# A change to a kernel

A Trainium2 kernel in raw Bass. Each change is traced through the code before it is run; then its result is given, and at the end why.

## The inputs

From the reference program:

~~~python
kernel_name = 'mk_conv_preact_d4_conv_nchw512_r2_907f02'
~~~

The reference program's inputs, by name, type and shape:

~~~text
x: float32 [16, 256, 32, 32]
L0_conv_w: float32 [256, 256]
L0_conv_bias: float32 [256]
L1_conv_w_v: float32 [32, 32, 8]
L1_conv_w1: float32 [16, 32, 8]
L1_conv_gn_gamma: float32 [128]
L1_conv_gn_beta: float32 [128]
L1_conv_w2: float32 [18, 16]
L1_conv_b2: float32 [18]
L2_conv_dw_w: float32 [256, 1, 3, 3]
L2_conv_dw_b: float32 [256]
L2_conv_bn1_g: float32 [256]
L2_conv_bn1_b: float32 [256]
L2_conv_bn1_m: float32 [256]
L2_conv_bn1_v: float32 [256]
L2_conv_pw_w: float32 [256, 256, 1, 1]
L2_conv_pw_b: float32 [256]
L2_conv_bn2_g: float32 [256]
L2_conv_bn2_b: float32 [256]
L2_conv_bn2_m: float32 [256]
L2_conv_bn2_v: float32 [256]
L3_conv_dw_w: float32 [256, 1, 3, 3]
L3_conv_dw_b: float32 [256]
L3_conv_ln_g: float32 [256]
L3_conv_ln_b: float32 [256]
L3_conv_off_w: float32 [256, 288]
L3_conv_off_b: float32 [288]
L3_conv_mask_w: float32 [256, 144]
L3_conv_mask_b: float32 [144]
L3_conv_in_w: float32 [256, 256]
L3_conv_in_b: float32 [256]
L3_conv_out_w: float32 [256, 256]
L3_conv_out_b: float32 [256]
~~~

## The kernel

This version passes the check below. Parts that the changes do not touch are left out, as marked.

~~~python
from contextlib import ExitStack
import concourse.bass as bass
import numpy as np
from concourse import mybir
F32 = mybir.dt.float32
I32 = mybir.dt.int32
ALU = mybir.AluOpType
ACT = mybir.ActivationFunctionType
AX = mybir.AxisListType
P = 128
B, C, H, W = 16, 256, 32, 32
K = C // P
N = H * W
HALF = N // 2
HR = H // 2
TILES = N // P
TR = P // W
GN_EPS, LN_EPS, BN_EPS = 1e-5, 1e-5, 1e-5
DW_THRESH, PW_THRESH = 4.0, 0.001
TAPS = 9
G = 16
CG = C // G
OM = G * 3 * TAPS
R = 4
D = 2 * R + 1
PADW = W + 2 * R
PADH = H + 2 * R
ROWF = PADW * CG
IMGR = TR + 2 * R
PIX = P
CORNERS = 4
PE_SUMMED = 4
COLS = {}
_at = 0
for _name, _n in (("q_bias", K), ("dw2_b", K), ("bn1_g", K), ("bn1_b", K), ("bn1_m", K), ("bn1_v", K),
                  ("pw_b", K), ("bn2_g", K), ("bn2_b", K), ("bn2_m", K), ("bn2_v", K), ("dw3_b", K),
                  ("ln_g", K), ("ln_b", K), ("out_b", K), ("t_gamma", 1), ("t_beta", 1),
                  ("dw2", K * TAPS), ("dw3", K * TAPS), ("b2", K * TAPS)):
    COLS[_name] = (_at, _n)
    _at += _n
NCOLS = _at
WTS = {}
_at = 0
for _name, _n in (("w0", C), ("wv", C), ("w1", P), ("pw", C), ("in_w", C), ("om_w", OM), ("out_w", C)):
    WTS[_name] = (_at, _n)
    _at += _n
NWTS = _at
CST = {}
_at = 0
for _name, _n in (("ident", P), ("group8", P), ("mean256", P), ("code", G * TAPS), ("group_of", G * TAPS),
                  ("group_iota", G), ("pixel_xy", TILES * 2), ("corner", CORNERS), ("minus_d", D),
                  ("grid", OM), ("half", 2), ("eps", 1)):
    CST[_name] = (_at, _n)
    _at += _n
NCST = _at
def build(nc, x_in, weights_in, w2x_in, cols_in, rows_in, consts_in, out, batches=B, layers=4):
    ctx = ExitStack()
    with ctx:
        def sb(name, shape, dt=F32):
            return ctx.enter_context(nc.sbuf_tensor(name, shape, dt))
        def sem(name):
            return ctx.enter_context(nc.semaphore(name))
        def dram(name, shape):
            return nc.dram_tensor(name, shape, F32, kind="Internal").ap()
        img_dram = dram("img_dram", [G * PADH * PADW, CG])
        om_dram = dram("om_dram", [G, TILES, PIX, 3 * TAPS])
        samp_dram = dram("samp_dram", [G, TILES, PIX, CG])
        wts = sb("wts", [P, K, NWTS])
        w2x = sb("w2x", [P, K, TAPS, P])
        cols = sb("cols", [P, NCOLS])
        rows = sb("rows", [P, C + OM])
        cst = sb("cst", [P, NCST])
        x = sb("x", [P, K, N])
        img = sb("img", [P, IMGR * ROWF])
        tb = sb("tb", [P, PIX, 3 * TAPS])
        hatx = sb("hatx", [P, D, TAPS, PIX])
        haty = sb("haty", [P, 2, TAPS, PIX])
        wy = sb("wy", [P, TAPS, PIX])
        prod = sb("prod", [P, 3, TAPS, PIX])
        tapped = sb("tapped", [P, 2, PIX * CG])
        om = sb("om", [P, TILES, OM])
        big = sb("big", [P, TILES, C])
        stats = sb("stats", [P, K, 2, 6])
        small = sb("small", [P, 64])
        keys = sb("keys", [P, TILES, G * TAPS])
        mout = sb("mout", [P, TILES, G * TAPS])
        onehot = sb("onehot", [P, G * TAPS])
        junk = sb("junk", [P, G * TAPS])
        rs = sb("rs", [P, 96])
        idx4 = sb("idx4", [P, CORNERS], I32)
        fli = sb("fli", [P, 2], I32)
        gat = sb("gat", [P, CORNERS, CG])
        gmix = sb("gmix", [P, G, CG])
        runs = sb("runs", [P, 2 * TILES + 2])
        runs_i = sb("runs_i", [1, TILES + 1], I32)
        flat = hatx[:, :, :, :].rearrange("p d t n -> p (d t n)")
        q = flat[:, 0:K * N].rearrange("p (k n) -> p k n", k=K)
        e = flat[:, K * N:K * N + K * C].rearrange("p (k n) -> p k n", k=K)
        et = flat[:, K * N + K * C:K * N + 2 * K * C].rearrange("p (k n) -> p k n", k=K)
        late = K * N + 2 * K * C
        xvp_n = K * (H + 2) * (W + 2)
        xvp = flat[:, late:late + xvp_n].rearrange("p (k h w) -> p k h w", k=K, h=H + 2)
        tr = flat[:, late + xvp_n:late + xvp_n + N]
        late = late + xvp_n + N
        acc = flat[:, late:late + K * N].rearrange("p (k n) -> p k n", k=K)
        pwm = flat[:, late + K * N:late + K * N + K * C].rearrange("p (k n) -> p k n", k=K)
        assert late + K * N + K * C <= D * TAPS * PIX
        tmp = tapped[:, 0, :].rearrange("p (b n) -> p b n", b=4)
        qT = big
        samp = big[:, :, :].rearrange("p t c -> p (t c)")
        flag = tapped[:, 1, 0:TILES * G * TAPS].rearrange("p (t m) -> p t m", t=TILES)
        xp = img[:, 0:xvp_n].rearrange("p (k h w) -> p k h w", k=K, h=H + 2)
        def cst_(name):
            a, n = CST[name]
            return cst[:, a:a + n]
        def col(name, i=0, n=1):
            return cols[:, COLS[name][0] + i:COLS[name][0] + i + n]
        def wt(name, k, a=0, n=None):
            s, m = WTS[name]
            return wts[:, k, s + a:s + a + (m if n is None else n)]
        ident = cst_("ident")
        ps = ctx.enter_context(nc.psum_tensor("ps", [P, 8, 512], F32))
        s_load = sem("s_weights_loaded")
        s_x = sem("s_x_loaded")
        s_stored = sem("s_x_stored")
        s_zero = sem("s_border_zeroed")
        s_zeroed_dram = sem("s_dram_border_zeroed")
        s_xpz = sem("s_xp_border_zeroed")
        s_gz = sem("s_samp_zeroed")
        s_vset = sem("s_vector_setup")
        s_gset = sem("s_pool_setup")
        s_v = sem("s_vector_chain")
        s_a = sem("s_scalar_chain")
        s_gstat = sem("s_channel_stats")
        s_gsum = sem("s_group_stats")
        s_var = sem("s_group_variance")
        s_rstd = sem("s_group_rstd")
        s_norm = sem("s_normed")
        s_q = sem("s_q_psum")
        s_qs = sem("s_q_sbuf")
        s_qt = sem("s_qT_psum")
        s_qtv = sem("s_qT_sbuf_by_vector")
        s_qta = sem("s_qT_sbuf_by_scalar")
        s_sc = sem("s_scores_psum")
        s_mx = sem("s_score_max")
        s_e = sem("s_exp_scores")
        s_et = sem("s_eT_psum")
        s_ets = sem("s_eT_sbuf")
        s_att = sem("s_attention_psum")
        s_t1 = sem("s_t_psum")
        s_tsc = sem("s_t_scale")
        s_tr = sem("s_t_relu")
        s_xv = sem("s_xv_psum")
        s_xvs = sem("s_xv_sbuf")
        s_xvz = sem("s_xv_border_zeroed")
        s_w = sem("s_kernel_psum")
        s_wu = sem("s_kernel_used")
        s_dw = sem("s_depthwise_done")
        s_h = sem("s_h_relu")
        s_pwm = sem("s_pruned_pointwise_weights")
        s_pw = sem("s_pointwise_psum")
        s_h2 = sem("s_h2_relu")
        s_flat = sem("s_normed_unbordered")
        s_xpr = sem("s_xproj_psum")
        s_xprs = sem("s_xproj_sbuf")
        s_imgw = sem("s_img_in_dram")
        s_dw3 = sem("s_depthwise3_done")
        s_mean = sem("s_ln_mean_psum")
        s_cent = sem("s_ln_centered")
        s_sq = sem("s_ln_squared")
        s_lvar = sem("s_ln_var_psum")
        s_sd = sem("s_ln_sd")
        s_xhat = sem("s_ln_normed")
        s_gelu = sem("s_gelu")
        s_om = sem("s_om_psum")
        s_oms = sem("s_om_sbuf")
        s_msub = sem("s_mask_minus_max")
        s_mexp = sem("s_mask_exp")
        s_omr = sem("s_om_final")
        s_omw = sem("s_om_in_dram")
        s_tb = sem("s_om_by_group_loaded")
        s_img = sem("s_img_by_group_loaded")
        s_cnt = sem("s_sparse_counts")
        s_cntr = sem("s_sparse_count_max")
        s_runs = sem("s_sparse_runs")
        s_hx = sem("s_hat_x")
        s_hy = sem("s_hat_y")
        s_wyd = sem("s_wy")
        s_prod = sem("s_hat_products")
        s_wd = sem("s_tap_weight_psum")
        s_tap = sem("s_tapped_for_sum")
        s_tapv = sem("s_tap_weight_used")
        s_vacc = sem("s_vector_sum")
        s_vmul = sem("s_vector_tap")
        s_psum = sem("s_tensor_sum")
        s_samp = sem("s_sampled")
        s_sampw = sem("s_sampled_in_dram")
        s_sampp = sem("s_sampled_by_pixel")
        s_rv = sem("s_sparse_chain")
        s_idx = sem("s_sparse_indices")
        s_gat = sem("s_sparse_gathered")
        s_mixed = sem("s_sparse_added")
        s_oT = sem("s_outT_psum")
        s_oTs = sem("s_outT_sbuf")
        s_fin = sem("s_out_psum")
        s_xdone = sem("s_x_final")
        N_LOAD = 5
        block = ctx.enter_context(nc.Block())
        def bank(b, n=512, at=0):
            return ps[:, b, at:at + n]
        def rows_of(t3, k, half):
            return t3[:, k, 1 + half * HR:1 + (half + 1) * HR, 1:1 + W]
        def shifted(t3, k, i, j, r0=0, nr=H):
            return t3[:, k, r0 + i:r0 + i + nr, j:j + W]
        @block.sync
        def _(sp):
            sp.dma_start(wts[:, :, :], weights_in.rearrange("k p n -> p k n")).then_inc(s_load, 16)
            sp.dma_start(w2x[:, :, :, :].rearrange("p k t n -> p (k t n)"), w2x_in).then_inc(s_load, 16)
            sp.dma_start(cols[:, :], cols_in).then_inc(s_load, 16)
            sp.dma_start(rows[:, :], rows_in).then_inc(s_load, 16)
            sp.dma_start(cst[:, :], consts_in).then_inc(s_load, 16)
            sp.wait_ge(s_zero, 1)
            sp.dma_start(img_dram.rearrange("(p n) c -> p (n c)", p=P), img[:, 0:G * PADH * PADW * CG // P])\
                .then_inc(s_zeroed_dram, 16)
            sp.wait_ge(s_zeroed_dram, 16)
            with sp.Fori(0, batches) as n:
                sp.wait_ge(s_stored, n * 16)
                sp.dma_start(x[:, :, :], x_in[bass.ds(n, 1)].rearrange("o (k p) n -> p (o k) n", p=P))\
                    .then_inc(s_x, 16)
                if layers > 3:
                    grouped = img_dram.rearrange("(g y x) c -> y x g c", g=G, y=PADH)
                    for t in range(TILES):
                        sp.wait_ge(s_xprs, n * TILES + t + 1)
                        for r in range(TR):
                            y = R + t * TR + r
                            sp.dma_start(grouped[y, R:R + W], big[r * W:(r + 1) * W, t, :].rearrange(
                                "p (g c) -> p g c", g=G)).then_inc(s_imgw, 16)
                    sp.wait_ge(s_imgw, (n + 1) * 16 * TILES * TR)
                    sp.wait_ge(s_dw3, n * 2 + 2)
                    gs = img_dram.rearrange("(g y x) c -> g (y x c)", g=G, y=PADH)
                    for g in range(G):
                        src = bass.AP(gs.tensor, g * PADH * ROWF, [[TR * ROWF, TILES], [1, IMGR * ROWF]])
                        sp.dma_start(img[g * TILES:(g + 1) * TILES, :], src).then_inc(s_img, 16)
                    sp.wait_ge(s_omr, n + 1)
                    for t in range(TILES):
                        sp.dma_start(om_dram[:, t].rearrange("g n m -> n g m"),
                                     om[:, t, :].rearrange("p (g m) -> p g m", g=G)).then_inc(s_omw, 16)
                    sp.wait_ge(s_omw, (n + 1) * 16 * TILES)
                    sp.dma_start(tb[:, :, :].rearrange("p n m -> p (n m)"),
                                 om_dram.rearrange("g t n m -> (g t) (n m)")).then_inc(s_tb, 16)
                    sp.wait_ge(s_samp, n + 1)
                    sp.dma_start(samp_dram.rearrange("g t n c -> (g t) (n c)"), samp).then_inc(s_sampw, 16)
                    sp.wait_ge(s_sampw, (n + 1) * 16)
                    for t in range(TILES):
                        sp.dma_start(big[:, t, :].rearrange("p (g c) -> p g c", g=G),
                                     samp_dram[:, t].rearrange("g n c -> n g c")).then_inc(s_sampp, 16)
                sp.wait_ge(s_xdone, n + 1)
                sp.dma_start(out[bass.ds(n, 1)].rearrange("o (k p) n -> p (o k) n", p=P), x[:, :, :])\
                    .then_inc(s_stored, 16)
            sp.wait_ge(s_stored, 16 * batches)
        @block.tensor
        def _(pe):
            pe.wait_ge(s_load, 16 * N_LOAD)
            def group_stats(j, c):
                pe.wait_ge(s_gstat, j)
                pe.matmul(bank(7, c), cst_("group8"), small[:, 0:c], start=True, stop=True).then_inc(s_gsum, 1)
            with pe.Fori(0, batches) as n:
                stat0 = n * (5 if layers > 1 else 1) if layers < 4 else n * 5
                if layers in (1, 2, 3):
                    stat0 = n * {1: 1, 2: 3, 3: 4}[layers]
                group_stats(stat0 + 1, 4)
                pe.wait_ge(s_norm, n * layers + 1)
                for m in range(K):
                    for h in range(2):
                        for k in range(K):
                            mm = pe.matmul(bank(2 * m + h), wt("w0", k, m * P, P), rows_of(xp, k, h),
                                           start=(k == 0), stop=(k == K - 1))
                        mm.then_inc(s_q, 1)
                pe.wait_ge(s_qs, n * 4 + 4)
                for j in range(4):
                    for t in (2 * j, 2 * j + 1):
                        for m in range(K):
                            mm = pe.transpose(bank(j, P, (t % 2) * C + m * P), q[:, m, t * P:(t + 1) * P], ident)
                    mm.then_inc(s_qt, 1)
                pe.wait_ge(s_qtv, n * 2 + 2)
                pe.wait_ge(s_qta, n * 2 + 2)
                for m in range(K):
                    for t in range(TILES):
                        mm = pe.matmul(bank(4, C, m * C), qT[:, t, m * P:(m + 1) * P], qT[:, t, :],
                                       start=(t == 0), stop=(t == TILES - 1))
                mm.then_inc(s_sc, 1)
                pe.wait_ge(s_e, n * 2 + 2)
                for d in range(K):
                    for m in range(K):
# ... lines 295 to 366 left out
                    def weight(dy, d):
                        u = n * (D * D) + dy * D + d
                        pe.wait_ge(s_prod, u + 1)
                        if d >= 2:
                            pe.wait_ge(s_tapv, u - 1)
                        for p in range(TAPS):
                            mm = pe.matmul(bank(4 + d % 2, PIX), ident, prod[:, d % 3, p, :],
                                           start=(p == 0), stop=(p == TAPS - 1))
                        mm.then_inc(s_wd, 1)
# ... lines 376 to 401 left out
        def _(ve):
# ... lines 403 to 424 left out
            with ve.Fori(0, batches) as n:
                per = VLINKS[layers]
                def link(ins):
                    chain["k"] += 1
                    ins.then_inc(s_v, 1)
                    ve.wait_ge(s_v, n * per + chain["k"])
# ... lines 431 to 450 left out
                def group_norm(stat):
                    mean = moments(lambda k, h: x[:, k, h * HALF:(h + 1) * HALF], K, stat)
                    for k in range(K):
                        last = vec.tensor_scalar(xp[:, k, 1:1 + H, 1:1 + W], x[:, k, :].rearrange("p (h w) -> p h w", h=H),
                                                 mean[:, k:k + 1], small[:, 28 + k:29 + k], ALU.subtract, ALU.mult)
                    last.then_inc(s_norm, 1)
# ... lines 457 to 537 left out
                if layers > 3:
# ... lines 539 to 564 left out
                    red = junk[:, 0:TILES * G]
                    wide = red.rearrange("p (a o) -> p a o", o=1).broadcast_to([P, TILES * G, TAPS])
                    link(vec.tensor_reduce(red, mask, AX.X, ALU.max))
                    vec.tensor_tensor(mask, mask, wide, ALU.subtract).then_inc(s_msub, 1)
# ... lines 569 to 580 left out
                    vec.tensor_tensor(mask, mask, m3, ALU.subtract).then_inc(s_omr, 1)
                    code = cst_("code").rearrange("p (o m) -> p o m", o=1).broadcast_to([P, TILES, G * TAPS])
                    link(vec.tensor_tensor(keys[:, :, :], flag[:, :, :], code, ALU.mult))
                    vec.tensor_reduce(runs[:, 0:TILES], flag[:, :, :], AX.X, ALU.add).then_inc(s_cnt, 1)
# ... lines 585 to 587 left out
                    for t in range(TILES):
                        prev = runs[:, base:base + 1] if t == 0 else runs[:, TILES + t - 1:TILES + t]
                        link(vec.tensor_tensor(runs[:, TILES + t:TILES + t + 1], prev, runs[:, TILES + t:TILES + t + 1], ALU.add))
                    vec.tensor_copy(runs_i[0:1, 0:1], runs[0:1, base:base + 1])
                    vec.tensor_copy(runs_i[0:1, 1:TILES + 1], runs[0:1, TILES:2 * TILES]).then_inc(s_runs, 1)
                    ve.wait_ge(s_runs, n + 1)
                    link(vec.tensor_copy(runs[:, base:base + 1], runs[:, 2 * TILES - 1:2 * TILES]))
                    ve.wait_ge(s_img, (n + 1) * 16 * G)
                    ve.wait_ge(s_gz, n + 1)
                    imgv = img[:, :].rearrange("p (y x) -> p y x", y=IMGR)
                    spread = [TR, W, CG]
                    with ve.Fori(0, D) as dy:
                        for d in range(D):
                            u = n * (D * D) + dy * D + d
                            ve.wait_ge(s_wd, u + 1)
                            wtap = bank(4 + d % 2, PIX).rearrange("p (r x o) -> p r x o", r=TR, o=1)\
                                .broadcast_to([P] + spread)
                            src = imgv[:, bass.ds(dy, TR), d * CG:(d + W) * CG].rearrange("p r (x c) -> p r x c", c=CG)
                            if d < PE_SUMMED:
                                v = (n * D + dy) * PE_SUMMED + d
                                if d >= 2:
                                    ve.wait_ge(s_psum, v - 1)
                                else:
                                    ve.wait_ge(s_psum, (n * D + dy) * PE_SUMMED)
                                dst = tapped[:, d % 2, :].rearrange("p (r x c) -> p r x c", r=TR, c=CG)
                                vec.tensor_tensor(dst, wtap, src, ALU.mult).then_inc(s_tap, 1)
                                ve.wait_ge(s_tap, v + 1)
                                vec.memset(small[0:1, 63:64], 0.0).then_inc(s_tapv, 1)
                            else:
                                for b in range(2):
                                    rr = slice(b * TR // 2, (b + 1) * TR // 2)
                                    v2 = ((n * D + dy) * (D - PE_SUMMED) + d - PE_SUMMED) * 2 + b
                                    dst = ps[:, 6:8, :].rearrange("p b n -> p (b n)")
                                    ins = vec.tensor_tensor(dst.rearrange("p (r x c) -> p r x c", r=TR // 2, c=CG),
                                                            wtap[:, rr], src[:, rr], ALU.mult)
                                    ins.then_inc(s_vmul, 1)
                                    ve.wait_ge(s_vmul, v2 + 1)
                                    o = samp[:, b * 1024:(b + 1) * 1024]
                                    last = vec.tensor_tensor(o, o, dst, ALU.add)
                                    last.then_inc(s_vacc, 1)
                                    ve.wait_ge(s_vacc, v2 + 1)
                                vec.memset(small[0:1, 63:64], 0.0).then_inc(s_tapv, 1)
                    ve.wait_ge(s_psum, (n + 1) * D * PE_SUMMED)
                    vec.tensor_tensor(samp, samp, ps[:, 0:4, :].rearrange("p b n -> p (b n)"), ALU.add)\
                        .then_inc(s_samp, 1)
                    ve.wait_ge(s_sampp, (n + 1) * 16 * TILES)
                    with ve.Fori(0, TILES) as t:
                        first = ve.value_load(runs_i[0:1, bass.ds(t, 1)], min_val=0, max_val=1 << 20)
                        end = ve.value_load(runs_i[0:1, bass.ds(t + 1, 1)], min_val=0, max_val=1 << 20)
                        omt = om[:, bass.ds(t, 1), :].rearrange("p o (g c m) -> p (o g) c m", g=G, c=3)
                        key = keys[:, bass.ds(t, 1), :].rearrange("p o m -> p (o m)")
                        mo = mout[:, bass.ds(t, 1), :].rearrange("p o m -> p (o m)")
                        g3 = lambda ap: ap.rearrange("p (g m) -> p g m", g=G)
                        with ve.Fori(first, end) as it:
                            rk = {"k": 0}
                            def rlink(ins):
                                rk["k"] += 1
                                ins.then_inc(s_rv, 1)
                                ve.wait_ge(s_rv, it * RLINKS + rk["k"])
                            top, sel, pos, flr, frac = rs[:, 0:8], rs[:, 8:12], rs[:, 12:14], rs[:, 14:16], rs[:, 16:18]
                            wxa, wya, w4 = rs[:, 18:20], rs[:, 20:22], rs[:, 22:26]
                            lin, gsel = rs[:, 26:28], rs[:, 28:44]
                            val, up = rs[:, 44:60], rs[:, 60:62]
                            rlink(vec.max(top, key))
                            rlink(vec.tensor_scalar(top[:, 0:1], top[:, 0:1], 0.5, None, ALU.max))
                            rlink(vec.tensor_scalar(onehot[:, :], key, top[:, 0:1], None, ALU.is_equal))
                            for c, table in enumerate((omt[:, :, 0, :], omt[:, :, 1, :], g3(mo), g3(cst_("group_of")))):
                                last = vec.scalar_tensor_tensor(out=g3(junk[:, :]), in0=g3(onehot[:, :]), scalar=1.0, in1=table,
                                                                op0=ALU.mult, op1=ALU.mult, accum_out=sel[:, c:c + 1])
                                rlink(last)
                            vec.scalar_tensor_tensor(out=key, in0=key, scalar=top[:, 0:1], in1=key,
                                                     op0=ALU.not_equal, op1=ALU.mult)
                            rlink(vec.tensor_tensor(pos, sel[:, 0:2], cst_("pixel_xy")[:, bass.ds(t * 2, 2)], ALU.add))
                            rlink(vec.tensor_scalar(pos, pos, -2.0, float(H), ALU.max, ALU.min))
                            rlink(vec.tensor_copy(fli[:, :], pos))
                            rlink(vec.tensor_copy(flr, fli[:, :]))
                            rlink(vec.tensor_tensor(up, flr, pos, ALU.is_gt))
                            rlink(vec.tensor_tensor(flr, flr, up, ALU.subtract))
                            rlink(vec.tensor_scalar(lin[:, 0:1], sel[:, 3:4], float(PADH * PADW), flr[:, 0:1], ALU.mult, ALU.add))
                            rlink(vec.scalar_tensor_tensor(out=lin[:, 1:2], in0=flr[:, 1:2], scalar=float(PADW), in1=lin[:, 0:1],
                                                           op0=ALU.mult, op1=ALU.add))
                            vec.tensor_scalar(idx4[:, :], cst_("corner"), lin[:, 1:2], None, ALU.add).then_inc(s_idx, 1)
                            rlink(vec.tensor_tensor(frac, pos, flr, ALU.subtract))
                            vec.tensor_copy(wxa[:, 1:2], frac[:, 0:1])
                            vec.tensor_scalar(wxa[:, 0:1], frac[:, 0:1], -1.0, 1.0, ALU.mult, ALU.add)
                            vec.tensor_scalar(wya[:, 1:2], frac[:, 1:2], sel[:, 2:3], None, ALU.mult)
                            rlink(vec.tensor_scalar(up[:, 0:1], frac[:, 1:2], -1.0, 1.0, ALU.mult, ALU.add))
                            rlink(vec.tensor_scalar(wya[:, 0:1], up[:, 0:1], sel[:, 2:3], None, ALU.mult))
                            for c in range(2):
                                last = vec.tensor_scalar(w4[:, 2 * c:2 * c + 2], wxa, wya[:, c:c + 1], None, ALU.mult)
                            vec.tensor_scalar(gsel, cst_("group_iota"), sel[:, 3:4], None, ALU.is_equal)
                            rlink(last)
                            ve.wait_ge(s_gat, it * 64 + 64)
                            rlink(vec.tensor_tensor(gat[:, :, :], gat[:, :, :], w4.rearrange("p (k o) -> p k o", o=1)
                                                    .broadcast_to([P, CORNERS, CG]), ALU.mult))
                            rlink(vec.tensor_reduce(val, gat[:, :, :].rearrange("p k c -> p c k"), AX.X, ALU.add))
                            rlink(vec.tensor_tensor(gmix[:, :, :], gsel.rearrange("p (g o) -> p g o", o=1).broadcast_to([P, G, CG]),
                                                    val.rearrange("p (o c) -> p o c", o=1).broadcast_to([P, G, CG]), ALU.mult))
                            o = big[:, bass.ds(t, 1), :].rearrange("p o c -> p (o c)")
                            rlink(vec.tensor_tensor(o, o, gmix[:, :, :].rearrange("p g c -> p (g c)"), ALU.add))
                            assert rk["k"] == RLINKS, rk
                    vec.memset(small[0:1, 62:63], 0.0).then_inc(s_mixed, 1)
                    for j in range(4):
                        if j % 2 == 0:
                            ve.wait_ge(s_oT, n * 2 + j // 2 + 1)
                        vec.tensor_copy(q[:, j // 2, j % 2 * HALF:(j % 2 + 1) * HALF], bank(4 + j)).then_inc(s_oTs, 1)
                    for m in range(K):
                        for h in range(2):
                            ve.wait_ge(s_fin, n * 4 + 2 * m + h + 1)
                            o = x[:, m, h * HALF:(h + 1) * HALF]
                            last = vec.scalar_tensor_tensor(out=o, in0=bank(2 * m + h), scalar=col("out_b", m),
                                                            in1=o, op0=ALU.add, op1=ALU.add)
                    link(last)
                vec.memset(small[0:1, 61:62], 0.0).then_inc(s_xdone, 1)
                assert chain["k"] == per, chain
        @block.scalar
        def _(ac):
            act = nc.scalar
            ac.wait_ge(s_load, 16 * N_LOAD)
            ac.wait_ge(s_vset, 12)
            with ac.Fori(0, batches) as n:
                for m in range(K):
                    for h in range(2):
                        ac.wait_ge(s_q, n * 4 + 2 * m + h + 1)
                        act.activation(q[:, m, h * HALF:(h + 1) * HALF], bank(2 * m + h), ACT.Identity,
                                       bias=col("q_bias", m)).then_inc(s_qs, 1)
                for j in (1, 3):
                    ac.wait_ge(s_qt, n * 4 + j + 1)
                    act.activation(qT[:, 2 * j:2 * j + 2, :].rearrange("p t c -> p (t c)"), bank(j), ACT.Copy)\
                        .then_inc(s_qta, 1)
                ac.wait_ge(s_mx, n + 1)
                for m in range(K):
                    act.activation(e[:, m, :], bank(4, C, m * C), ACT.Exp, bias=small[:, 32 + m:33 + m],
                                   accum_out=small[:, 34 + m:35 + m]).then_inc(s_e, 1)
                if layers > 1:
                    ac.wait_ge(s_xvz, n + 1)
                    for m in range(K):
                        for h in range(2):
                            ac.wait_ge(s_xv, n * 4 + 2 * m + h + 1)
                            act.activation(rows_of(xvp, m, h), bank(2 + 2 * m + h).rearrange("p (h w) -> p h w", w=W),
                                           ACT.Copy).then_inc(s_xvs, 1)
                    ac.wait_ge(s_tsc, n + 1)
                    act.activation(tr, ps[:, 0:2, :].rearrange("p b n -> p (b n)"), ACT.Relu, bias=small[:, 41:42],
                                   scale=small[:, 40:41]).then_inc(s_tr, 1)
                if layers > 2:
                    for k in range(K):
                        ac.wait_ge(s_dw, n * 2 + k + 1)
                        act.activation(q[:, k, :], acc[:, k, :], ACT.Relu, bias=col("dw2_b", k), scale=col("bn1_g", k))\
                            .then_inc(s_h, 1)
                    for m in range(K):
                        for h in range(2):
                            ac.wait_ge(s_pw, n * 4 + 2 * m + h + 1)
                            act.activation(acc[:, m, h * HALF:(h + 1) * HALF], bank(2 * m + h), ACT.Relu,
                                           bias=col("pw_b", m), scale=col("bn2_g", m)).then_inc(s_h2, 1)
                if layers > 3:
                    ac.wait_ge(s_norm, n * layers + 4)
                    for k in range(K):
                        act.activation(acc[:, k, :].rearrange("p (h w) -> p h w", h=H), xp[:, k, 1:1 + H, 1:1 + W], ACT.Copy)\
                            .then_inc(s_flat, 1)
                    ac.wait_ge(s_xpr, n * 4 + 4)
                    for k in range(K):
                        ac.wait_ge(s_cent, n * 2 + k + 1)
                        act.activation(acc[:, k, :], q[:, k, :], ACT.Square).then_inc(s_sq, 1)
                    for h in range(2):
                        ac.wait_ge(s_lvar, n * 2 + h + 1)
                        act.activation(tr[:, h * HALF:(h + 1) * HALF], bank(4 + h), ACT.Sqrt, bias=cst_("eps"))\
                            .then_inc(s_sd, 1)
                    for k in range(K):
                        ac.wait_ge(s_xhat, n * 2 + k + 1)
                        act.activation(q[:, k, :], q[:, k, :], ACT.Gelu, bias=col("ln_b", k), scale=col("ln_g", k))\
                            .then_inc(s_gelu, 1)
                    ac.wait_ge(s_msub, n + 1)
                    mask = om[:, :, :].rearrange("p t (g c m) -> p (t g) c m", g=G, c=3)[:, :, 2, :]
                    act.activation(mask, mask, ACT.Exp).then_inc(s_mexp, 1)
                    ac.wait_ge(s_tb, n * 16 + 16)
                    tv = tb[:, :, :].rearrange("p n (c m) -> p c m n", c=3)
                    tx, ty = tv[:, 0], tv[:, 1]
                    ac.wait_ge(s_om, n * TILES + TILES)
                    for d in range(D):
                        act.activation(hatx[:, d], tx, ACT.Abs, bias=cst_("minus_d")[:, d:d + 1]).then_inc(s_a, 1)
                    for d in range(D):
                        ac.wait_ge(s_a, n * 2 * D + d + 1)
                        act.activation(hatx[:, d], hatx[:, d], ACT.Relu, bias=1.0, scale=-1.0).then_inc(s_hx, 1)
                    for dy in range(D):
                        if dy >= 2:
                            ac.wait_ge(s_wyd, n * D + dy - 1)
                        act.activation(haty[:, dy % 2], ty, ACT.Abs, bias=cst_("minus_d")[:, dy:dy + 1]).then_inc(s_a, 1)
                        ac.wait_ge(s_a, n * 2 * D + D + dy + 1)
                        act.activation(haty[:, dy % 2], haty[:, dy % 2], ACT.Relu, bias=1.0, scale=-1.0).then_inc(s_hy, 1)
        @block.gpsimd
        def _(po):
            pool = nc.gpsimd
            po.wait_ge(s_vset, 2)
            po.wait_ge(s_load, 16 * N_LOAD)
            for bn in ("bn1", "bn2"):
                pool.tensor_tensor(col(bn + "_v", 0, K), col(bn + "_v", 0, K), cst_("half")[:, 0:K], ALU.pow)\
                    .then_inc(s_gset, 1)
            with po.Fori(0, batches) as n:
                nst = {1: 1, 2: 3, 3: 4, 4: 5}[layers]
                def rstd(stat, c):
                    po.wait_ge(s_var, stat)
                    pool.tensor_tensor(small[:, 28:28 + c], small[:, 24:24 + c], cst_("half")[:, 0:c], ALU.pow)\
                        .then_inc(s_rstd, 1)
                po.wait_ge(s_zeroed_dram, 16)
                if layers > 3:
                    po.wait_ge(s_samp, n)
                else:
                    po.wait_ge(s_xdone, n)
                pool.memset(xp[:, :, :, :], 0.0).then_inc(s_xpz, 1)
                rstd(n * nst + 1, K)
                if layers > 1:
                    if layers > 3:
                        po.wait_ge(s_prod, n * (D * D))
                    pool.memset(xvp[:, :, :, :], 0.0).then_inc(s_xvz, 1)
                    rstd(n * nst + 2, K)
                    rstd(n * nst + 3, 1)
                if layers > 2:
                    rstd(n * nst + 4, K)
                if layers > 3:
                    rstd(n * nst + 5, K)
                    po.wait_ge(s_cnt, n + 1)
                    pool.partition_all_reduce(runs[:, TILES:2 * TILES], runs[:, 0:TILES], P,
                                              bass.bass_isa.ReduceOp.max).then_inc(s_cntr, 1)
                    mk = tb[:, :, :].rearrange("p n (c m) -> p c m n", c=3)[:, 2]
                    po.wait_ge(s_imgw, (n + 1) * 16 * TILES * TR)
                    pool.memset(samp, 0.0).then_inc(s_gz, 1)
                    po.wait_ge(s_hx, n * D + D)
                    with po.Fori(0, D) as dy:
                        po.wait_ge(s_hy, n * D + dy + 1)
                        po.wait_ge(s_prod, (n * D + dy) * D)
                        hy = haty[:, bass.ds(dy % 2, 1)].rearrange("p o m n -> p (o m) n")
                        pool.tensor_tensor(wy[:, :, :], hy, mk, ALU.mult).then_inc(s_wyd, 1)
                        po.wait_ge(s_wyd, n * D + dy + 1)
                        for d in range(D):
                            u = n * (D * D) + dy * D + d
                            if d >= 3:
                                po.wait_ge(s_wd, u - 2)
                            else:
                                po.wait_ge(s_wd, n * (D * D) + dy * D)
                            pool.tensor_tensor(prod[:, d % 3], wy[:, :, :], hatx[:, d], ALU.mult).then_inc(s_prod, 1)
                    po.wait_ge(s_runs, n + 1)
                    with po.Fori(0, TILES) as t:
                        first = po.value_load(runs_i[0:1, bass.ds(t, 1)], min_val=0, max_val=1 << 20)
                        end = po.value_load(runs_i[0:1, bass.ds(t + 1, 1)], min_val=0, max_val=1 << 20)
                        with po.Fori(first, end) as it:
                            po.wait_ge(s_idx, it + 1)
                            for c in range(CORNERS):
                                pool.indirect_dma_start(
                                    out=gat[:, c, :], out_offset=None, in_=img_dram,
                                    in_offset=bass.IndirectOffsetOnAxis(ap=idx4[:, c:c + 1], axis=0)).then_inc(s_gat, 16)
VLINKS = {1: 8, 2: 39, 3: 66, 4: 109}
RLINKS = 23
def consts():
    out = np.zeros((P, NCST), np.float32)
    def put(name, value):
        a, n = CST[name]
        out[:, a:a + n] = value
    put("ident", np.eye(P))
    put("group8", np.kron(np.eye(P // 8), np.full((8, 8), 1 / 8)))
    put("mean256", 1 / C)
    put("code", G * TAPS - np.arange(G * TAPS))
    put("group_of", np.arange(G * TAPS) // TAPS)
    put("group_iota", np.arange(G))
    pix = np.arange(P)
    put("pixel_xy", np.stack([v for t in range(TILES) for v in (pix % W, t * TR + pix // W)], 1))
    put("corner", R * PADW + R + np.array([0, 1, PADW, PADW + 1]))
    put("minus_d", R - np.arange(D))
    grid = np.zeros((G, 3, TAPS))
    grid[:, 0], grid[:, 1] = np.arange(TAPS) // 3 - 1, np.arange(TAPS) % 3 - 1
    put("grid", grid.reshape(-1))
    put("half", -0.5)
    put("eps", LN_EPS)
    return out
PERMS = ((0, 1, 2, 3, 4, 5, 6, 7), (3, 0, 1, 2, 5, 6, 7, 4), (2, 3, 0, 1, 6, 7, 4, 5), (1, 2, 3, 0, 7, 4, 5, 6),
         (4, 5, 6, 7, 0, 1, 2, 3), (5, 6, 7, 4, 3, 0, 1, 2), (6, 7, 4, 5, 2, 3, 0, 1), (7, 4, 5, 6, 1, 2, 3, 0))
def tap_perms():
    a = np.arange(TAPS).reshape(3, 3)
    turned = [a, np.rot90(a, 1), np.rot90(a, 2), np.rot90(a, 3),
              np.rot90(a.T, 3), np.rot90(a.T, 2), np.rot90(a.T, 1), a.T]
    return np.stack([t.reshape(-1) for t in turned])
def lay_out(inp):
    a = {k: np.asarray(v) for k, v in inp.items()}
    def chunks(w):
        return w.reshape(K, P, -1)
    def d4(w):
        perms = np.array(PERMS)
        full = w[:, :, perms]
        return full.transpose(1, 3, 0, 2).reshape(w.shape[1] * 8, w.shape[0] * 8)
    off = a["L3_conv_off_w"].reshape(C, G, TAPS, 2)
    offb = a["L3_conv_off_b"].reshape(G, TAPS, 2)
    om_w = np.stack([off[..., 0], off[..., 1], a["L3_conv_mask_w"].reshape(C, G, TAPS)], 2).reshape(C, OM)
    om_b = np.stack([offb[..., 0], offb[..., 1], a["L3_conv_mask_b"].reshape(G, TAPS)], 1).reshape(OM)
    parts = {"w0": a["L0_conv_w"].T, "wv": d4(a["L1_conv_w_v"]), "w1": d4(a["L1_conv_w1"]),
             "pw": a["L2_conv_pw_w"].reshape(C, C).T, "in_w": a["L3_conv_in_w"], "om_w": om_w, "out_w": a["L3_conv_out_w"]}
    weights = np.concatenate([chunks(parts[name]) for name in WTS], 2)
    perm = tap_perms()
    w2 = a["L1_conv_w2"].reshape(K, TAPS, P // 8)
    w2x = np.zeros((P // 8, 8, K, TAPS, P // 8, 8), np.float32)
    for g in range(8):
        for c in range(P // 8):
            w2x[:, g, :, :, c, g] = w2[:, perm[g], :].transpose(2, 0, 1)
    b2 = a["L1_conv_b2"].reshape(K, TAPS)[:, perm]
    b2 = np.tile(b2.transpose(1, 0, 2).reshape(8, K * TAPS), (P // 8, 1))
    def two(v):
        return v.reshape(K, P).T
    def taps(w):
        return w.reshape(K, P, TAPS).transpose(1, 0, 2).reshape(P, K * TAPS)
    c = {"q_bias": two(a["L0_conv_bias"]), "dw2_b": two(a["L2_conv_dw_b"]), "pw_b": two(a["L2_conv_pw_b"]),
         "dw3_b": two(a["L3_conv_dw_b"]), "ln_g": two(a["L3_conv_ln_g"]), "ln_b": two(a["L3_conv_ln_b"]),
         "out_b": two(a["L3_conv_out_b"]), "t_gamma": a["L1_conv_gn_gamma"].reshape(P, 1),
         "t_beta": a["L1_conv_gn_beta"].reshape(P, 1), "dw2": taps(a["L2_conv_dw_w"]), "dw3": taps(a["L3_conv_dw_w"]),
         "b2": b2}
    for bn in ("bn1", "bn2"):
        for v in "gbmv":
            c[f"{bn}_{v}"] = two(a[f"L2_conv_{bn}_{v}"])
    cols = np.concatenate([c[name] for name in COLS], 1)
    rows = np.tile(np.concatenate([a["L3_conv_in_b"], om_b])[None], (P, 1))
    arrays = {"x_in": a["x"].reshape(B, C, N), "weights_in": weights, "w2x_in": w2x.reshape(P, K * TAPS * P),
              "cols_in": cols, "rows_in": rows, "consts_in": consts()}
    return {k: np.ascontiguousarray(v) for k, v in arrays.items()}
def kernel(**inputs):
    import concourse.bacc as bacc
    from concourse.bass_utils import run_bass_kernel_spmd as run
    arrays = lay_out(inputs)
    nc = bacc.Bacc("TRN2", target_bir_lowering=False, num_devices=1)
    args = {k: nc.dram_tensor(k, v.shape, F32, kind="ExternalInput").ap() for k, v in arrays.items()}
    out = nc.dram_tensor("out", (B, C, N), F32, kind="ExternalOutput").ap()
    build(nc, out=out, **args)
    r = run(nc, [arrays], core_ids=[0])
    return r.results[0]["out"].reshape(B, C, H, W)
~~~

## The check

Each version is built for the chip and then run in the instruction-level simulator with its race detector on. The run must end, and the outputs must be finite and agree with the reference within bounds. A version can fail by a data race, a semaphore race, a deadlock, NaN or inf, wrong values, a read of memory that it has not written, or a refusal by the build. The simulator fills memory that was never written with NaN and refuses most reads of bytes that still belong to an earlier tile.

## Change 1, to the kernel above

~~~diff
--- before.py
+++ after.py
@@ -90,6 +90,7 @@
         idx4 = sb("idx4", [P, CORNERS], I32)
         fli = sb("fli", [P, 2], I32)
         gat = sb("gat", [P, CORNERS, CG])
+        ptick = sb("ptick", [1, 1])
         gmix = sb("gmix", [P, G, CG])
         runs = sb("runs", [P, 2 * TILES + 2])
         runs_i = sb("runs_i", [1, TILES + 1], I32)
@@ -199,6 +200,8 @@
         s_rv = sem("s_sparse_chain")
         s_idx = sem("s_sparse_indices")
         s_gat = sem("s_sparse_gathered")
+        s_gatu = sem("s_sparse_gathered_used")
+        s_gd = sem("s_sparse_gather_done")
         s_mixed = sem("s_sparse_added")
         s_oT = sem("s_outT_psum")
         s_oTs = sem("s_outT_sbuf")
@@ -677,9 +680,10 @@
                                 last = vec.tensor_scalar(w4[:, 2 * c:2 * c + 2], wxa, wya[:, c:c + 1], None, ALU.mult)
                             vec.tensor_scalar(gsel, cst_("group_iota"), sel[:, 3:4], None, ALU.is_equal)
                             rlink(last)
-                            ve.wait_ge(s_gat, it * 64 + 64)
-                            rlink(vec.tensor_tensor(gat[:, :, :], gat[:, :, :], w4.rearrange("p (k o) -> p k o", o=1)
-                                                    .broadcast_to([P, CORNERS, CG]), ALU.mult))
+                            ve.wait_ge(s_gd, it + 1)
+                            vec.tensor_tensor(gat[:, :, :], gat[:, :, :], w4.rearrange("p (k o) -> p k o", o=1)
+                                              .broadcast_to([P, CORNERS, CG]), ALU.mult).then_inc(s_gatu, 1)
+                            ve.wait_ge(s_gatu, it + 1)
                             rlink(vec.tensor_reduce(val, gat[:, :, :].rearrange("p k c -> p c k"), AX.X, ALU.add))
                             rlink(vec.tensor_tensor(gmix[:, :, :], gsel.rearrange("p (g o) -> p g o", o=1).broadcast_to([P, G, CG]),
                                                     val.rearrange("p (o c) -> p o c", o=1).broadcast_to([P, G, CG]), ALU.mult))
@@ -835,8 +839,12 @@
                                 pool.indirect_dma_start(
                                     out=gat[:, c, :], out_offset=None, in_=img_dram,
                                     in_offset=bass.IndirectOffsetOnAxis(ap=idx4[:, c:c + 1], axis=0)).then_inc(s_gat, 16)
+                            po.wait_ge(s_gat, 16 * CORNERS)
+                            pool.memset(ptick[:, :], 0.0).then_inc(s_gd, 1)
+                            po.inc_swdge_sem([s_gat], [16 * CORNERS], mode="sub")
+                            po.wait_ge(s_gd, it + 1)
 VLINKS = {1: 8, 2: 39, 3: 66, 4: 109}
-RLINKS = 23
+RLINKS = 22
 def consts():
     out = np.zeros((P, NCST), np.float32)
     def put(name, value):
~~~

### Trace

1. The hunks in order.
 - `ptick`, an SBUF tensor `[1, 1]`, is added after `gat`.
 - Semaphores `s_gatu` and `s_gd` are added.
 - Vector's sparse loop waits on `s_gd` at `it + 1` instead of `s_gat` at `it * 64 + 64`. The multiply into `gat` leaves the `rlink` chain, increments `s_gatu`, and is followed by a wait on it.
 - Pool, after four gathers, waits `s_gat >= 64`, memsets `ptick` with an increment of `s_gd`, subtracts 64 from `s_gat`, and waits `s_gd >= it + 1`.
 - `RLINKS` goes from 23 to 22.

2. Space and operand. `ptick` is four bytes per partition before any rounding, so the growth is small. `pool.memset(ptick[:, :], 0.0)` writes SBUF fp32, and the Trainium skill lists memset among Pool's operations and bars Pool only from PSUM. Nobody reads `ptick`, so there is no uninitialised read. Two more semaphores go on top of a list of well under a hundred, against the 256 on the core, of which some are reserved.

3. Does the chain still count to its constant? The rlinks per trip are:
 - max, clamp, equality: 3;
 - four accumulating selections: 7;
 - pos add, clamp, copy to integer, copy back, `up`, `flr`: 13;
 - `lin` 0 and 1: 15;
 - `frac`: 16;
 - `up[:, 0:1]` and `wya[:, 0:1]`: 18;
 - `rlink(last)`: 19;
 - reduce, `gmix`, add to `o`: 22.

 The old multiply made 23. The new `RLINKS = 22` matches the assertion. On trip `it` the waits run from `it * 22 + 1` to `it * 22 + 22`, so trip 0 ends at 22, trip 1 begins at 23, and trip 10 ends at 242.

4. Is the multiply still separated from the reduce that reads it? It carries `.then_inc(s_gatu, 1)` and the next line is `ve.wait_ge(s_gatu, it + 1)`. `s_gatu` has no other incrementer. Trip 0 waits for 1 and trip 10 for 11, so the reduce follows the completed multiply. The `w4` inputs are completed by `rlink(last)`. `gsel` is issued after `last` and carries no increment, but it was already there; its reader `gmix` comes after the completed multiply and reduce, two later Vector instructions in a FIFO engine.

5. Does Vector see all four gathered corners? Each gather adds 16 through `.then_inc(s_gat, 16)`. From a value of 0, `po.wait_ge(s_gat, 16 * CORNERS)` needs all 64, hence every engine's share of every corner. The semaphore is shared by four DMAs in flight, but only the full total is used, so no partial count passes. The memset is issued after that wait, its completion raises `s_gd`, and Vector waits for `it + 1`. On trip 0, `s_gat` reaches 64, `s_gd` becomes 1 and Vector reads `gat`. The data path gather, Pool, Vector is closed by these two waits.

6. Can the next gathers overwrite `gat` too early? They need `po.wait_ge(s_idx, it + 1)`. For trip 1 that is `s_idx >= 2`, raised by Vector's `idx4` write of trip 1. That write comes after trip 0's last `rlink`, by which the multiply and the reduce over `gat` have both completed. Removing the multiply from the chain loses nothing. `idx4` itself is rewritten only after Vector has passed `s_gd`, which follows the landing of all four gathers, so the index reads have ended too.

7. The counts over loops. `first` and `end` come from `runs_i`, and the final run value is copied back into `runs[:, base:base + 1]`, so `it` continues across tiles and batches. `s_gd` gains one per trip from one instruction. If the first batch ended at trip 39, `s_gd` would be 40 and the next batch's trip 40 would wait for 41. Both engines load the same two bounds, so both sides run the same trips for each tile. `s_gat` goes 0, 64, 0, 64, and no use of its former cumulative threshold remains in the printed code.

8. Can the subtraction meet the wrong wait? On trip 0 the order on Pool is wait 64, memset, subtract, wait `s_gd >= 1`. The last wait does not prove the subtraction, since `s_gd` is raised by the memset before it. On trip 1 a stale 64 would satisfy `po.wait_ge(s_gat, 64)` before the new gathers land, so the subtraction must precede that wait. Both are in the Pool stream, with `po.wait_ge(s_idx, 2)` and four gathers between them. The Trainium skill places semaphore operations on the sequencer itself, which also processes the waits; if the subtraction is of that kind, it precedes the wait. If it is run by the Q7 cores, dispatch is not completion and no printed semaphore covers it. The Trainium skill does not say how `inc_swdge_sem` is executed.

9. Can that subtraction hurt another waiter? Vector no longer waits on `s_gat`, so no other engine can miss 64 before it is removed. This is where the move to `s_gd` matters: Pool is the sole waiter and the sole subtractor. The new increments of trip 1 come from gathers issued after the subtraction, and all the old ones were confirmed by the wait before it. The total therefore cannot go below zero or mix two trips, provided the Pool stream keeps its order.

10. Can it hang? Pool needs `s_idx` on trip `it`, which Vector raises before waiting for `s_gd`. Vector needs `s_gd`, which Pool raises after its gathers with no wait on Vector in between. Pool's closing wait is on its own memset, issued before it. No cycle exists. Successive memsets of `ptick` are separated by that closing wait, so they do not race.

11. Weighing. Data values, the chain count and progress all close. The riskiest access is the next `po.wait_ge(s_gat, 16 * CORNERS)` after the subtraction: Pool's own stream orders it, and Pool is its only waiter, but the subtraction has no completion signal of its own. A semaphore race is the main alternative, and a refusal of the subtract operation is a smaller one. As nothing printed establishes an asynchronous subtraction, the forecast is a narrow pass.

Verdict before the run: it passes the check (chance of passing: 54 in 100).

### Result

The version passed the check.

## Why change 1 passed

A near version failed with a semaphore race:

~~~text
SemaphoreRace: DVE (I-1946) waits for semaphore $178 s_sparse_gathered >= 64 but is not ordered after Pool (I-2376) (decremented it to 0), which can make it false again: on hardware the wait may pass before that, after it, or never.
~~~

From that version to this one:

~~~diff
--- before.py
+++ after.py
@@ -91,4 +91,5 @@
         fli = sb("fli", [P, 2], I32)
         gat = sb("gat", [P, CORNERS, CG])
+        ptick = sb("ptick", [1, 1])
         gmix = sb("gmix", [P, G, CG])
         runs = sb("runs", [P, 2 * TILES + 2])
@@ -201,4 +202,5 @@
         s_gat = sem("s_sparse_gathered")
         s_gatu = sem("s_sparse_gathered_used")
+        s_gd = sem("s_sparse_gather_done")
         s_mixed = sem("s_sparse_added")
         s_oT = sem("s_outT_psum")
@@ -679,5 +681,5 @@
                             vec.tensor_scalar(gsel, cst_("group_iota"), sel[:, 3:4], None, ALU.is_equal)
                             rlink(last)
-                            ve.wait_ge(s_gat, 16 * CORNERS)
+                            ve.wait_ge(s_gd, it + 1)
                             vec.tensor_tensor(gat[:, :, :], gat[:, :, :], w4.rearrange("p (k o) -> p k o", o=1)
                                               .broadcast_to([P, CORNERS, CG]), ALU.mult).then_inc(s_gatu, 1)
@@ -838,6 +840,8 @@
                                     out=gat[:, c, :], out_offset=None, in_=img_dram,
                                     in_offset=bass.IndirectOffsetOnAxis(ap=idx4[:, c:c + 1], axis=0)).then_inc(s_gat, 16)
-                            po.wait_ge(s_gatu, it + 1)
+                            po.wait_ge(s_gat, 16 * CORNERS)
+                            pool.memset(ptick[:, :], 0.0).then_inc(s_gd, 1)
                             po.inc_swdge_sem([s_gat], [16 * CORNERS], mode="sub")
+                            po.wait_ge(s_gd, it + 1)
 VLINKS = {1: 8, 2: 39, 3: 66, 4: 109}
 RLINKS = 22
~~~

The place most likely to break is the subtraction on `s_gat`: after it the value returns to 0, so any wait for 64 that is ordered neither before nor after it could become false again. In this version Pool is the only engine that waits on `s_gat`. It runs `po.wait_ge(s_gat, 16 * CORNERS)` and later `po.inc_swdge_sem([s_gat], [16 * CORNERS], mode="sub")` in its own stream. Vector learns of the landed gathers from `s_gd`, which is only ever incremented, so `ve.wait_ge(s_gd, it + 1)` stays true once met.

The near version had Vector itself on `ve.wait_ge(s_gat, 16 * CORNERS)`, with Pool waiting `s_gatu` before the subtraction. The message names exactly that pair: DVE waiting for `s_sparse_gathered >= 64`, not ordered after the Pool instruction that "decremented it to 0". Waiting `s_gatu` puts one trip's subtraction after that trip's use, but nothing put Vector's wait of the next trip after the subtraction; a stale 64 could pass it. The message gives no trip, but the same trip's wait is ordered before the subtraction through `s_gatu`, so the wait it means is a later trip's.

The rule comes from the message: a wait must be ordered with a decrement that can make it false.

The trace in hindsight. The forecast was right. Step 9 decided it: "Pool is the sole waiter and the sole subtractor", with step 5 closing the data path through `s_gd`. Recounted, the rlinks are 3, 7, 13, 15, 16, 18, 19 and 22, so the constant holds; trip 10 ends at 11 × 22 = 242. Steps 8 and 11 left open how `inc_swdge_sem` is executed, a guess about builder behaviour; the pass shows the checker takes the subtraction and Pool's next wait as ordered, and that the build accepts it. It settles nothing about completion of that subtraction on the chip (not run).

To carry over. When a cumulative semaphore is changed to one that is subtracted back each trip, check that every wait on it is ordered with the subtraction, the next trip's wait included; here that held because the waiter and the subtractor are one engine and the other engine waits on a count that only grows.
